# A change to a kernel

A Trainium2 kernel in raw Bass. Each change is traced through the code before it is run; then its result is given, and at the end why.

## The inputs

From the reference program:

~~~python
kernel_name = 'mk_cond_seq_d4_seqx_r4_7df1fe'
~~~

The reference program's inputs, by name, type and shape:

~~~text
x: float32 [4, 512, 512]
itok_B_17_1546: int32 [4]
itok_B_1_2: int32 [4]
_lenS: int32 [4]
L0_cond_Wq: float32 [512, 512]
L0_cond_Wk: float32 [512, 512]
L0_cond_Wv: float32 [512, 512]
L0_cond_Wp: float32 [512, 512]
L0_cond_bp: float32 [512]
L0_cond_cW1: float32 [512, 2048]
L0_cond_cb1: float32 [2048]
L0_cond_cW2: float32 [2048, 512]
L0_cond_cb2: float32 [512]
L0_cond_mW1: float32 [1024, 2048]
L0_cond_mb1: float32 [2048]
L0_cond_mW2: float32 [2048, 512]
L0_cond_mb2: float32 [512]
L1_cond_W_down: float32 [3, 512, 256]
L1_cond_b_down: float32 [3, 256]
L1_cond_W_up: float32 [3, 256, 512]
L1_cond_b_up: float32 [3, 512]
L1_cond_gamma: float32 [3, 512]
L1_cond_beta: float32 [3, 512]
L2_cond_Wq: float32 [512, 512]
L2_cond_Wk: float32 [512, 512]
L2_cond_Wv: float32 [512, 512]
L2_cond_Wp: float32 [512, 512]
L2_cond_bp: float32 [512]
L2_cond_cW1: float32 [512, 2048]
L2_cond_cb1: float32 [2048]
L2_cond_cW2: float32 [2048, 512]
L2_cond_cb2: float32 [512]
L2_cond_mW1: float32 [1024, 2048]
L2_cond_mb1: float32 [2048]
L2_cond_mW2: float32 [2048, 512]
L2_cond_mb2: float32 [512]
L3_cond_W_down: float32 [3, 512, 256]
L3_cond_b_down: float32 [3, 256]
L3_cond_W_up: float32 [3, 256, 512]
L3_cond_b_up: float32 [3, 512]
L3_cond_ln_w: float32 [3, 512]
L3_cond_ln_b: float32 [3, 512]
~~~

## The kernel

This version passes the check below. Parts that the changes do not touch are left out, as marked.

~~~python
from contextlib import ExitStack
import numpy as np
import concourse.bass as bass
from concourse import mybir
F32, F32R, I32 = mybir.dt.float32, mybir.dt.float32r, mybir.dt.int32
ACT, ALU, AX = mybir.ActivationFunctionType, mybir.AluOpType, mybir.AxisListType
P = 128
D = 512
T = 512
KT = D // P
HID = 2048
HC = 256
MC = HC // P
CH = HID // HC
BATCHES, GROUP, LAYERS, ROLES = 4, 2, 2, 3
ROUNDS = LAYERS * BATCHES // GROUP
# ... lines 17 to 25 left out
PAIR_PARTS = ((0, 2, 1), (6, 1, 1), (3, 2, 2), (2, 2, 2))
# ... lines 27 to 31 left out
FOLDS = 2 * LAYERS
# ... lines 33 to 113 left out
    before, total = [], 0
# ... lines 115 to 222 left out
EARLY = (3, 5)
BATCHES_READY, READY_IN = {}, {}
for prep_layer in range(LAYERS):
    prep_left = list(PIECES_READY)
    for prep_n in range(-len(EARLY) if prep_layer == 0 else 0, SLOTS):
        prep_size = EARLY[prep_n] if prep_n < 0 else 2 if prep_n < CH else 3
# ... lines 229 to 232 left out
    return sum(per_piece(kind) for before in range(layer + 1) for kind, _ in BATCHES_READY.get((before, n), ()))
PLAIN_RING = {"P": 4, "A0": 0, "A1": 4, "U0": 8, "U1": 14, "d0": 0, "d1": 4, "u0": 8, "u1": 14}
def build(nc, x_t, codes, roles, fold_w, cms_w, mod_w, ada_w, vecs, avecs, out):
    folded = nc.dram_tensor("folded", (FOLDS, 2, P, PIECE), F32, kind="Internal").ap()
    ready_w = nc.dram_tensor("ready_w", (LAYERS, len(PIECE_AT), STAGE_BLOCKS, P, BLK), F32, kind="Internal").ap()
    ready_pair = nc.dram_tensor("ready_pair", (LAYERS, PAIRS, STAGE_BLOCKS, P, 2 * BLK), F32, kind="Internal").ap()
    x_mid = nc.dram_tensor("x_mid", (2, P, GROUP, KT, T), F32, kind="Internal").ap()
    ctx = ExitStack()
    with ctx:
# ... lines 242 to 273 left out
        vec = place("vec", [P, LAYERS, NVEC])
        avec = place("avec", [P, LAYERS * BATCHES, NAVEC])
        cbias = place("cbias", [P, LAYERS * BATCHES, KT])
# ... lines 277 to 292 left out
        copied, summed_once, prepared = ({n: sem(f"{name}{n + len(EARLY)}") for n in range(-len(EARLY), SLOTS - 1)}
# ... lines 294 to 296 left out
        fold_out = [sem("fold_out0"), sem("fold_out1")]
# ... lines 298 to 346 left out
        def staged(key):
            if key[1] == "E":
                first, n, step = PAIR_PARTS[key[3]]
                return stage_pair[:, first:first + (n - 1) * step + 1:step, :]
# ... lines 351 to 367 left out
        def batch_in(r, n):
            layer = 0 if r == 0 else r // 2 + 1 if r % 2 else LAYERS
# ... lines 370 to 420 left out
        def pair_lo(blk, j):
            return ph_lo[:, PAIR_PH[blk] + j, :] if blk in PAIR_PH else vc[:, PAIR_VC[blk][1] + j, :]
        def pair_raw(blk, j):
            return {B11: raw, T1: raw, T3: raw}.get(blk, raw_odd)[:, {B11: 0, T1: 0, T3: 2, B21: 0, T4: 0, B22: 2, T2: 2}[blk] + j, :]
        PAIR_TILE = {B11: (0, 1), B21: (0, 1), B22: (2, 3)}
        def hsum_at(r, n, blk):
            return r * ROUND_HSUMS + PAIR_HSUMS + len(HID_SUMS) * (n - CH) + HID_SUMS.index(blk) + 1
        def gelu_at(r, n, tile):
            order = (0, 1, 2, 3) if n == 0 else (0, 2, 3, 1) if amid(n) or n == CH else (0, 3, 1, 2)
            return (r * SLOTS + n) * 4 + order.index(tile) + 1
        block = ctx.enter_context(nc.Block())
        @block.sync
        def _(sp):
            def load(key, src):
                at = STAGE_OF[key]
                sp.wait_ge(w_lo, STAGE_FREE[key])
                sp.dma_start(stage[at][:, 0:4, :].rearrange("p k n -> p (k n)"), src).then_inc(stage_in[at], 16)
            def load_ready(key):
                layer, at = key[0] // 2, STAGE_OF[key]
                to = stage_pair if key[1] == "E" else stage[at]
                n = READY_IN[layer, key[1:]]
                sp.wait_ge(w_lo, STAGE_FREE[key])
                sp.wait_ge(prepared[n], 16 * batch_count(layer, n, lambda kind: 2))
                sp.dma_start(to[:, :, :], ready_piece(layer, *key[1:]).rearrange("b p n -> p b n")).then_inc(stage_in[at], 16)
            def prepare(layer, slot):
                under = ((A11, 0, 0), (A12, 0, 1), (S4, 0, 1), (S1, 1, 0), (S3, 1, 0), (S2, 1, 1), (A22, 1, 1))
                for kind, n in BATCHES_READY[layer, slot]:
                    to = ready_piece(layer, kind, n)
                    if n < CH:
                        piece = cms_w[2 * (layer * CH + n) + (kind == "E"), :, :]
                    else:
                        piece = mod_w[3 * (layer * CH + n - CH) + "ACD".index(kind), :, :]
                    if kind == "D":
                        halves = piece.rearrange("p (k m n) -> p k m n", k=2, m=2)
                        for first, last, m in ((A11, A12, 0), (S1, S2, 1), (S3, A22, 1)):
                            first, last = DOWN_AT[first], DOWN_AT[last]
                            sp.dma_start(to[first:last + 1:last - first, :, :].rearrange("b p n -> p b n"),
                                         halves[:, :, m, :]).then_inc(copied[slot], 16)
                        sp.dma_start(to[DOWN_AT[S4], :, :], halves[:, 1, 0, :]).then_inc(copied[slot], 16)
                    elif kind == "E":
                        chunks = cms_w[2 * (layer * CH + n - 1) + 1, :, :], piece
                        for block, m, k in under:
                            sp.dma_start(to[DOWN_AT[block], :, :].rearrange("p (k n) -> p k n", k=2),
                                         chunks[k].rearrange("p (k m n) -> p k m n", k=2, m=2)[:, :, m, :]).then_inc(copied[slot], 16)
                    else:
                        halves = piece.rearrange("p (k m n) -> p k m n", k=4, m=2)
                        for block, m, k in under:
                            sp.dma_start(to[UP_AT[block], :, :].rearrange("p (k n) -> p k n", k=2),
                                         halves[:, 2 * k:2 * k + 2, m, :]).then_inc(copied[slot], 16)
            def load_attend(r):
                layer = r // 2
                for w, names in enumerate((("A0", "A1"), ("U0", "U1"))):
                    sp.wait_ge(fold_out[w], layer * 16 + 16)
                    for q, name in enumerate(names):
                        load((r, name), folded[2 * layer + w, q, :, :])
            def load_up(r, n, part="A"):
                load_ready((r, part, n))
            def load_down(r, n):
                layer = r // 2
                if n < CH:
                    load((r, "D", n), cms_w[2 * (layer * CH + n) + 1, :, :])
                elif seven(n):
                    load_ready((r, "D", n))
                else:
                    load((r, "D", n), mod_w[3 * (layer * CH + n - CH) + 2, :, :])
            def load_pair(r, n):
                load_ready((r, "E", n))
            def load_ada(r, b, q):
                role = sp.value_load(role_sb[0:1, (r % 2) * GROUP + b:(r % 2) * GROUP + b + 1], min_val=0, max_val=ROLES - 1)
                src = ada_w[bass.ds(((r // 2) * ROLES + role) * 2 + q, 1), :, :].rearrange("a p n -> (a p) n")
                load((r, "du"[q] + str(b)), src)
            def keep_x(r):
                to = x_mid[r] if r < 2 else out[r - 2]
                done = x_kept if r < 2 else out_done
                for n in range(GROUP * KT):
                    sp.wait_ge(x_final, r * GROUP * KT + n + 1)
                    sp.dma_start(to[:, n // KT, n % KT, :], xs[:, n // KT, n % KT, :]).then_inc(done, 16)
            for q in range(N_FOLD):
                if q >= 4:
                    sp.wait_ge(w_lo, q - 3)
# ... lines 501 to 513 stand in the diff
                        sp.wait_ge(x_kept, 16 * GROUP * KT * r)
                    else:
                        sp.wait_ge(out_done, 16 * GROUP * KT)
                    sp.dma_start(xs[:, :, :, :], x_t[1] if r == 1 else x_mid[r - 2]).then_inc(x_res, 16)
                for n in range(1, SLOTS):
                    if batch_in(r, n - 1) is not None:
                        prepare(batch_in(r, n - 1), n - 1)
                    if n + 1 < SLOTS:
                        load_up(r, n + 1)
                    else:
                        load_ada(r, 0, 0)
                        load_ada(r, 1, 0)
                    if n >= CH:
                        load_down(r, n)
                    if CH <= n + 1 < SLOTS:
                        load_up(r, n + 1, "C")
                    if n < CH and not paired(n):
                        load_down(r, n)
                    elif n % 2 == 0 and paired(n):
                        load_pair(r, n + 1)
                load_ada(r, 0, 1)
                load_ada(r, 1, 1)
                if r + 1 < ROUNDS:
                    sp.wait_ge(prod_done, prod_at(r, SLOTS - 1, Q3))
                    sp.dma_start(pc[:, :, :, :], x_t[1] if r == 0 else x_mid[r - 1]).then_inc(x_early, 16)
                    load_attend(r + 1)
            keep_x(ROUNDS - 1)
            sp.wait_ge(out_done, 16 * 2 * GROUP * KT)
        @block.gpsimd
        def _(pool):
            pool.memset(ident[:, :], 0.0).then_inc(iota_ready, 1)
            pool.memset(mean_f[:, :], 1.0 / D)
            pool.memset(eps[:, :], EPS)
            pool.iota(feat_i[:, :], pattern=[[P, KT]], base=0, channel_multiplier=1).then_inc(iota_ready, 1)
            pool.wait_ge(iota_ready, 1)
            pool.affine_select(out=ident[:, :], in_=ident[:, :], compare_op=ALU.not_equal, fill=1.0,
                               base=0, pattern=[[-1, P]], channel_multiplier=1).then_inc(const_ready, 1)
            pool.dma_start(role_sb[:, :], roles).then_inc(role_in, 16)
            pool.dma_start(vec[:, :, :], vecs).then_inc(small_in, 16)
            pool.dma_start(code_i[:, :], codes.to_broadcast((P, BATCHES))).then_inc(small_in, 16)
            pool.wait_ge(role_in, 16)
            for n in range(BATCHES):
                role = pool.value_load(role_sb[0:1, n:n + 1], min_val=0, max_val=ROLES - 1)
                for layer in range(LAYERS):
                    pool.dma_start(avec[:, BATCHES * layer + n, :],
                                  avecs[bass.ds(role + ROLES * layer, 1), :, :].rearrange("a p n -> (a p) n")).then_inc(avec_in, 16)
            def rows(w, block):
                return w[block, :, :].rearrange("(g q) n -> g (q n)", q=2048 // w.shape[2])
            def sum_once(layer, slot):
                pool.wait_ge(copied[slot], 16 * batch_count(layer, slot, COPIES.get))
                for kind, n in BATCHES_READY[layer, slot]:
                    w, at = ready_piece(layer, kind, n), UP_AT if kind in ("A", "C") else DOWN_AT
                    for block, more in ((S1, A22), (S3, A11), (S4, A22)):
                        pool.dma_start(rows(w, at[block]), rows(w, at[more]), accum_op=ALU.add, max_dma_last_dim=8192).then_inc(summed_once[slot], 16)
            def sum_twice(layer, slot):
                pool.wait_ge(summed_once[slot], 16 * batch_count(layer, slot, lambda kind: 3))
                for kind, n in BATCHES_READY[layer, slot]:
                    w, at = ready_piece(layer, kind, n), UP_AT if kind in ("A", "C") else DOWN_AT
                    for block in (S2, S4):
                        pool.dma_start(rows(w, at[block]), rows(w, at[S3]), accum_op=ALU.add, max_dma_last_dim=8192).then_inc(prepared[slot], 16)
            def sum_ahead(r, n):
                for step, before in ((sum_twice, 2), (sum_once, 1)):
                    if n >= before and batch_in(r, n - before) is not None:
                        step(batch_in(r, n - before), n - before)
            def hidden_sum(r, n, blk):
                if blk == T1:
                    pool.wait_ge(gelu_done, gelu_at(r, n, 2))
                    pool.wait_ge(h_lo, operand_at(r, n, B11))
                    pool.tensor_tensor(raw[:, 0, :], raw[:, 0, :], raw[:, 2, :], ALU.subtract).then_inc(hid_sum, 1)
                elif blk == T3:
                    pool.wait_ge(gelu_done, gelu_at(r, n, 3))
                    pool.wait_ge(hid_sum, hsum_at(r, n, T1))
                    pool.tensor_tensor(raw[:, 2, :], raw[:, 3, :], raw[:, 2, :], ALU.subtract).then_inc(hid_sum, 1)
                elif blk == T2:
                    pool.wait_ge(h_lo, operand_at(r, n, B22))
                    pool.wait_ge(hid_sum, hsum_at(r, n, T3))
                    pool.tensor_tensor(raw[:, 3, :], raw[:, 0, :], raw[:, 3, :], ALU.add).then_inc(hid_sum, 1)
                else:
                    pool.wait_ge(h_lo, operand_at(r, n, B21))
                    pool.wait_ge(hid_sum, hsum_at(r, n, T2))
                    pool.tensor_tensor(raw[:, 1, :], raw[:, 3, :], raw[:, 1, :], ALU.subtract).then_inc(hid_sum, 1)
            def pair_sum(r, i, blk, j):
                c = 2 * i
                if blk == T1:
                    pool.wait_ge(gelu_done, gelu_at(r, c, 2 + j))
                    pool.wait_ge(h_lo, pair_split_at(r, i, B11, j))
                    pool.tensor_tensor(raw[:, j, :], raw[:, j, :], raw[:, 2 + j, :], ALU.subtract).then_inc(hid_sum, 1)
                elif blk == T3:
                    pool.wait_ge(gelu_done, gelu_at(r, c + 1, 2 + j))
                    pool.wait_ge(hid_sum, pair_sum_at(r, i, T1, j))
                    pool.tensor_tensor(raw[:, 2 + j, :], raw_odd[:, 2 + j, :], raw[:, 2 + j, :], ALU.subtract).then_inc(hid_sum, 1)
                elif blk == T2:
                    pool.wait_ge(h_lo, pair_split_at(r, i, B22, j))
                    pool.wait_ge(hid_sum, pair_sum_at(r, i, T3, j))
                    pool.tensor_tensor(raw_odd[:, 2 + j, :], raw[:, j, :], raw_odd[:, 2 + j, :], ALU.add).then_inc(hid_sum, 1)
                else:
                    pool.wait_ge(h_lo, pair_split_at(r, i, B21, j))
                    pool.wait_ge(hid_sum, pair_sum_at(r, i, T2, j))
                    pool.tensor_tensor(raw_odd[:, j, :], raw_odd[:, 2 + j, :], raw_odd[:, j, :], ALU.subtract).then_inc(hid_sum, 1)
            def residual(r, b):
                if b == 0:
                    if r == 0:
                        pool.wait_ge(x_in, 16)
                    else:
# ... lines 618 to 626 stand in the diff
                    if n % 2 and paired(n):
                        pair_sum(r, i, T1, 0)
                        pair_sum(r, i, T1, 1)
                        sum_ahead(r, n)
                        for j in range(2):
                            pair_sum(r, i, T3, j)
                            pair_sum(r, i, T2, j)
                    elif n % 2 == 0:
                        pair_sum(r, i - 1, T4, 0)
                        pair_sum(r, i - 1, T4, 1)
                        sum_ahead(r, n)
                    else:
                        sum_ahead(r, n)
                residual(r, 0)
                for n in range(CH, SLOTS):
                    if n > CH:
                        hidden_sum(r, n - 1, T4)
                    else:
                        residual(r, 1)
                    sum_ahead(r, n)
                    if n < SLOTS - 1:
                        hidden_sum(r, n, T1)
                        hidden_sum(r, n, T3)
                        hidden_sum(r, n, T2)
        @block.tensor
        def _(pe):
            def tile(dst, parts, done_sem, ready=None, start=True):
                last = len(parts) - 1
                for n, (lh, ll, rh, rl) in enumerate(parts):
                    if ready:
                        ready(n)
                    pe.matmul(dst, lh, rh, start=start and n == 0, stop=False, skip_group_check=not start)
                    pe.matmul(dst, lh, rl, start=False, stop=False, skip_group_check=not start)
                    done = pe.matmul(dst, ll, rh, start=False, stop=n == last, skip_group_check=not start)
                if done_sem is not None:
                    done.then_inc(done_sem, 1)
            def plain_w(name, lo, hi):
                at = PLAIN_RING[name] * BLK
                return ring[:, 0, at + lo:at + hi], ring[:, 1, at + lo:at + hi]
            def fold(f):
                def operand(half, k):
                    hi, lo = fold_piece(f, 2 * half + k // 2)
                    return hi[:, k % 2, :], lo[:, k % 2, :]
                for m in range(KT):
                    if f >= 2:
                        pe.wait_ge(fold_raw, 4 * (f - 2) + m + 1)
                    parts = []
                    for k in range(KT):
                        lh, ll = operand(0, k)
                        parts.append((lh[:, m * P:(m + 1) * P], ll[:, m * P:(m + 1) * P], *operand(1, k)))
                    tile(bank[4 * (f % 2) + m][:, :], parts, fold_done,
                         (lambda k: pe.wait_ge(w_lo, 4 * f + 2 + k // 2 * 2)) if m == 0 else None)
            def project_y(b, m, dst):
                tile(dst, [(*plain_w(f"A{k // 2}", (k % 2) * D + m * P, (k % 2) * D + (m + 1) * P),
                            half_hi(xa, b, k), half_lo(xa, b, k)) for k in range(KT)], att_done)
            def project_v(b, m, dst):
                tile(dst, [(half_hi(xa, b, k)[:, m * P:(m + 1) * P], half_lo(xa, b, k)[:, m * P:(m + 1) * P],
                            *plain_w(f"U{k // 2}", (k % 2) * D, (k % 2 + 1) * D)) for k in range(KT)], att_done)
            def scores(b, m, dst):
                tile(dst, [(yp_hi(k)[:, m * P:(m + 1) * P], yp_lo(k)[:, m * P:(m + 1) * P],
                            half_hi(xa, b, k), half_lo(xa, b, k)) for k in range(KT)], att_done)
            def transposed(b, j, dst):
                for i in range(KT):
                    done = pe.transpose(dst[:, i * P:(i + 1) * P], pc[:, b, i, j * P:(j + 1) * P], ident[:, :])
                done.then_inc(att_done, 1)
            def attended(b, m, dst, p_hi, p_lo, ready=None):
                tile(dst, [(half_hi(vc, b, k)[:, m * P:(m + 1) * P], half_lo(vc, b, k)[:, m * P:(m + 1) * P],
                            p_hi(k), p_lo(k)) for k in range(KT)], att_done, ready)
            def stat(dst, b):
                pe.matmul(dst, mean_w[:, :], ls_hi(b), start=True, stop=False)
                pe.matmul(dst, mean_w[:, :], ls_lo(b), start=False, stop=True).then_inc(stat_done, 1)
            def norm_stat(r, what, banks):
                for b in range(GROUP):
                    pe.wait_ge(ls_lo_ready, r * 4 + (2 * what + b + 1))
                    stat(bank[banks[b]][:, :], b)
            V0_BANKS = (6, 7, 4, 5)
            def attend(r):
                before = r - 1
                s0, e0 = r * S_ATT, r * GROUP * KT
                pe.wait_ge(w_lo, W_AT[r, "A1"])
# ... lines 707 to 1011 left out
        def _(act):
# ... lines 1013 to 1363 left out
            def fold_copy(f):
                if f >= 2:
                    act.wait_ge(fold_out[f % 2], 16)
# ... lines 1367 to 1370 left out
                act.dma_start(folded[f].rearrange("q p n -> p q n"),
                              pc[:, f % 2, :, :].rearrange("p (q k) n -> p q (k n)", q=2)).then_inc(fold_out[f % 2], 16)
# ... lines 1373 to 1385 left out
            act.wait_ge(fold_out[0], 16 * LAYERS)
            act.wait_ge(fold_out[1], 16 * LAYERS)
            act.wait_ge(small_in, 32)
            act.wait_ge(avec_in, 16 * LAYERS * BATCHES)
# ... lines 1390 to 1418 left out
        def _(dve):
# ... lines 1420 to 1849 left out
            for layer in range(LAYERS):
# ... lines 1851 to 1853 left out
            dve.wait_ge(avec_in, 16 * LAYERS * BATCHES)
            dve.wait_ge(cbias_ready, LAYERS * BATCHES)
# ... lines 1856 to 1920 left out
~~~

## The check

Each version is built for the chip and then run in the instruction-level simulator with its race detector on. The run must end, and the outputs must be finite and agree with the reference within bounds. A version can fail by a data race, a semaphore race, a deadlock, NaN or inf, wrong values, a read of memory that it has not written, or a refusal by the build. The simulator fills memory that was never written with NaN and refuses most reads of bytes that still belong to an earlier tile.

## Change 1, to the kernel above

~~~diff
--- before.py
+++ after.py
@@ -501,13 +501,15 @@
                 sp.dma_start(fold_staging[:, q % 4, :], fold_w[q - q % 4 + FOLD_ORDER[q % 4]]).then_inc(fold_in[q % 4], 16)
             sp.wait_ge(role_in, 16)
             load_attend(0)
-            prepare(0, -2)
             for r in range(ROUNDS):
                 load((r, "P"), cms_w[2 * (r // 2) * CH, :, :])
                 if r == 0:
-                    prepare(0, -1)
+                    sp.wait_ge(fold_out[1], 16 * LAYERS)
+                    prepare(0, -2)
                 load_up(r, 1)
                 load_pair(r, 1)
+                if r == 0:
+                    prepare(0, -1)
                 if r:
                     keep_x(r - 1)
                     if r - 1 < 2:
@@ -618,9 +620,9 @@
                         pool.wait_ge(x_res, 16 * r)
                 pool.wait_ge(added, added_at(r, CH - 1, b, KT - 1))
                 pool.dma_start(xs[:, b, :, :], pc[:, b, :, :], accum_op=ALU.add).then_inc(res_added[b], 16)
-            for step in (sum_once, sum_twice):
-                for early in range(-len(EARLY), 0):
-                    step(0, early)
+            for early in range(-len(EARLY), 0):
+                sum_once(0, early)
+                sum_twice(0, early)
             for r in range(ROUNDS):
                 for n in range(1, CH):
                     i = n // 2
~~~

### Trace

1. Hunk 1 (SP): `prepare(0, -2)` moves from before the loop to after the r = 0 load of "P". A new `sp.wait_ge(fold_out[1], 16 * LAYERS)` (32) stands in front of it. `prepare(0, -1)` moves behind `load_up(0, 1)` and `load_pair(0, 1)`. It touches `ready_w`, `ready_pair`, `copied[-2]`, `copied[-1]` and the order of SP waits.
   Hunk 2 (Pool): the early sums go from once(-2), once(-1), twice(-2), twice(-1) to once(-2), twice(-2), once(-1), twice(-1). It touches `summed_once` and `prepared`.

2. Can the new wait be met? FOLDS = 4, so `fold_copy(f)` runs for f = 0..3. f = 1 and f = 3 each add 16 to `fold_out[1]`, giving 32. `fold_copy(3)` first waits for `fold_out[1]` at 16, so the two DMAs never share the count in flight; 32 means that both landed. Act itself waits for 32 on both semaphores afterwards, so the value is reached in the passing code.

3. Does fold 3 need something SP issues only after the new wait? Its inputs come from `fold_w` through `fold_staging`; all N_FOLD loads are issued before `load_attend(0)`. PE's `fold(3)` waits on `w_lo` 4f + 2 and up (14, 16) and on `fold_raw`. Act reaches its `fold_out` waits before `small_in` and the round work, and the DVE layer loop is printed before its `avec_in` wait. The stages already issued are A0, A1, U0, U1 and P. Nothing printed ties fold 3 to a "ready" piece. The exact interleaving inside Act and DVE is left out.

4. Could a load wait for a batch that SP has not prepared yet? `load_up(0, 1)` waits on `prepared[READY_IN[0, ("A", 1)]]`, and `load_pair(0, 1)` on `prepared[READY_IN[0, ("E", 1)]]`. Both now precede `prepare(0, -1)`. If either piece lay in slot -1, SP would block itself. EARLY = (3, 5): `EARLY[-2]` = 3 pieces go in slot -2 and 5 in slot -1. `prep_left = list(PIECES_READY)` is drawn from in list order as far as printed; the list is left out. Consumption order on SP is A1, E1, A2 (n = 1: `load_up(r, 2)`), then A3. A list kept in that order puts A1 and E1 among the first three. The lines that fix it are not printed; nothing shown contradicts it.

5. A2 and later: at n = 1 SP runs `prepare(batch_in(0, 0), 0)` if there is one, then `load_up(0, 2)`. By then both early batches have been issued, so pieces 4 to 8 are covered whichever they are.

6. Pool against SP. Under the old Pool order, once(-1) would wait for `copied[-1]` ahead of twice(-2), while SP at `load_up(0, 1)` waits for `prepared[-2]`: a cycle. With the new order, once(-2) needs `copied[-2]`, issued by SP before its load. twice(-2) then needs 16·3·3 = 144 on `summed_once[-2]`, supplied by nine DMAs. It raises `prepared[-2]` by 16·2·3 = 96, exactly what SP asks. Then SP passes, issues prepare(-1), and Pool continues. Hunk 2 therefore breaks that cycle.

7. Does Pool waiting longer in once(0, -1) starve SP's `STAGE_FREE` waits for A1 or E1? Those are `w_lo` counts over earlier pieces (fold, A, U, P). Pool's constants, `role_in`, `small_in` and `avec_in` transfers are issued before the sums. Its first later work is `pair_sum(0, 0, T1, 0)`, which needs chunk 1's gelu and therefore A1 anyway. No cycle shows.

8. Data order in DRAM. sum_once writes S1, S3, S4 after all copies of its slot have landed; sum_twice reads S3 and accumulates into S2 and S4 after the full `summed_once[slot]`. The Trainium skill's DMA page says accumulating DMAs need the earlier DMA's semaphore; each pair has it. Slots hold different pieces, so once(-1) beside an unfinished twice(-2) shares no bytes. SP reads a piece only after the full `prepared[n]`.

9. Semaphore races: `copied`, `summed_once` and `prepared` are per slot and their thresholds are full totals. `stage_in` order stays P, A1, E1, since `prepare` touches no stage. Every new operand is an old one.

10. Weighing: certain faults were not found. The riskiest place is `load_pair(0, 1)` ahead of `prepare(0, -1)`; the three-piece first batch, with `prepare(0, -2)` ahead and Pool's once/twice order, closes it, given a list in consumption order. A pass is forecast, with deadlock as the remaining risk.

Verdict before the run: it passes the check (chance of passing: 83 in 100).

### Result

The version passed the check. It also gave the right result on a Trainium2 chip.

## Why change 1 passed

A near version deadlocked:

~~~text
DeadlockException: Deadlock detected!
simulate(): machine quiescent with 60 timeline(s) still parked — deadlock:
  core 0 I-13775: parked on SemWait { wait: SyncWait { sync_type: semaphore, id: 100, ant_name: Some("stage_in0"), wait_mode: sem_ge_imm, wait_value: Some(48), wait_reg: None }, receive_overhead_ns: 8 }
  core 0 I-1493: parked on SemWait { wait: SyncWait { sync_type: semaphore, id: 106, ant_name: Some("copied1"), wait_mode: sem_ge_imm, wait_value: Some(560), wait_reg: None }, receive_overhead_ns: 8 }
[cut]
~~~

From that version to this one:

~~~diff
--- before.py
+++ after.py
@@ -621,7 +621,7 @@
                 pool.wait_ge(added, added_at(r, CH - 1, b, KT - 1))
                 pool.dma_start(xs[:, b, :, :], pc[:, b, :, :], accum_op=ALU.add).then_inc(res_added[b], 16)
-            for step in (sum_once, sum_twice):
-                for early in range(-len(EARLY), 0):
-                    step(0, early)
+            for early in range(-len(EARLY), 0):
+                sum_once(0, early)
+                sum_twice(0, early)
             for r in range(ROUNDS):
                 for n in range(1, CH):
~~~

In this version SP issues `prepare(0, -2)`, then `load_up(r, 1)` and `load_pair(r, 1)`, and only then `prepare(0, -1)`. The loads stop at `sp.wait_ge(prepared[n], ...)` until Pool finishes the batch with that index. Pool must therefore complete slot -2 without needing slot -1. The printed order does this: `sum_once(0, early)` is followed at once by `sum_twice(0, early)`, and slot -2 depends only on `copied[-2]` and `summed_once[-2]`.

The near version ran `sum_once` for both slots first. Its message shows a wait on `copied1` at 560. By the naming `{name}{n + len(EARLY)}`, `copied1` is slot -1, and 560 is 16 times 35: five pieces of seven copies. That matches `sum_once(0, -1)`. SP likely sat in a load wanting `prepared[-2]`, raised only by the `sum_twice(0, -2)` queued behind that wait. The SP line is not in the printed part of the message. The wait on `stage_in0` at 48 is likely a consumer of the load that never came.

The rule comes from the code: each queue issues in order, and the two queues may not each wait on what the other issues behind its own blocked wait. That A1 and E1 lie in slot -2 is fixed by lines left out; the pass is consistent with it.

The trace in hindsight. Step 6 decided it: the old Pool order forms the cycle that the near version met, and the new order breaks it. Its counts of 144, nine DMAs and 96 hold.

Step 7 is false in "needs chunk 1's gelu". `pair_sum(0, 0, T1, 0)` has `c = 2 * i`, so it waits on `gelu_at(0, 0, 2)`, chunk 0; chunk 1's gelu enters with T3. Whether its `h_lo` wait needs A1 rests on the order of the Act and DVE work, which is left out.

Step 4 guessed that the list is in consumption order, and step 3 left the Act and DVE interleaving open. The pass settles that neither blocks this version in the simulator; the chip run also gave the right result.

To carry over. When one queue's loads are moved ahead of work that feeds another queue, check that the other queue can finish what the loads await before it waits on the work now issued later.
